# A change to a kernel

A Trainium2 kernel in Tile. Each change is traced through the code before it is run; then its result is given, and at the end why.

## The inputs

The reference program's inputs, by name, type and shape:

~~~text
x: float32 [1024, 512]
src: int32 [16384]
dst: int32 [16384]
L0_gnn_W: float32 [512, 512]
L0_gnn_b: float32 [512]
L0_gnn_diffusion_weights: float32 [4]
L0_ffn_router_w: float32 [64, 512]
L0_ffn_bias: float32 [64]
L0_ffn_shared_w_gate: float32 [2, 256, 512]
L0_ffn_shared_w_up: float32 [2, 256, 512]
L0_ffn_shared_w_down: float32 [2, 512, 256]
L0_ffn_w_gate: float32 [64, 256, 512]
L0_ffn_w_up: float32 [64, 256, 512]
L0_ffn_w_down: float32 [64, 512, 256]
L1_gnn_wc: float32 [512, 512]
L1_gnn_wn: float32 [512, 512]
L1_gnn_bias: float32 [512]
L1_ffn_gate_w: float32 [8, 512]
L1_ffn_w1: float32 [8, 256, 512]
L1_ffn_w2: float32 [8, 512, 256]
L1_ffn_w3: float32 [8, 256, 512]
L1_ffn_sw1: float32 [256, 512]
L1_ffn_sw2: float32 [512, 256]
~~~

## The kernel

This version passes the check below. Parts that the changes do not touch are left out, as marked.

~~~python
import math
from contextlib import ExitStack
import numpy as np
import concourse.bass as bass
import concourse.tile as tile
from concourse import mybir
from concourse.masks import make_identity
F32 = mybir.dt.float32
F16 = mybir.dt.float16
I32 = mybir.dt.int32
U32 = mybir.dt.uint32
AF = mybir.ActivationFunctionType
# ... lines 13 to 16 left out
P = 128
NTOK = 1024
D = 512
NT = 8
NE = 64
F = 256
CAP = 192
# ... lines 24 to 28 left out
XS = 16.0
WS = 64.0
PS = XS * WS
# ... lines 32 to 36 left out
class Kern:
    def __init__(self, tc, A, es, dbg=None):
        self.tc, self.nc, self.A, self.es, self.dbg = tc, tc.nc, A, es, dbg or {}
# ... lines 40 to 45 left out
    def setup(self):
        nc = self.nc
        self.cp = cp = self.pool("consts")
        self.sp = self.pool("small", bufs=4)
        pp = self.pool("psum", space=PSUM)
        self.bk = []
# ... lines 52 to 65 left out
        self.mhalf = cp.tile([P, 1], F32, name="mhalf")
        nc.vector.memset(self.mhalf, -0.5)
    def ln_stats(self, x):
        nc, sp = self.nc, self.sp
# ... lines 70 to 75 left out
        rs = sp.tile([P, 1], F32, name="ln_rs")
        nc.gpsimd.tensor_tensor(rs, ve, self.mhalf, ALU.pow)
        nb = sp.tile([P, 1], F32, name="ln_nb")
        nc.vector.scalar_tensor_tensor(nb, mv[:, 0:1], -1.0, rs, ALU.mult, ALU.mult)
        return rs, nb
    def ln_norm(self, out, x):
        rs, nb = self.ln_stats(x)
# ... lines 83 to 92 left out
    def split_w(self, wh, wl, w):
        nc = self.nc
        nc.scalar.activation(wh, w, AF.Copy, scale=WS)
        nc.vector.scalar_tensor_tensor(wl, w, WS, wh, ALU.mult, ALU.subtract)
# ... lines 97 to 115 left out
    def edges(self, gp, C):
        nc, A, tc = self.nc, self.A, self.tc
# ... lines 118 to 156 left out
        for g in range(NB // GB):
# ... lines 158 to 164 left out
            for b in range(g * GB, g * GB + GB, 2):
                bank = self.bk[2 + (b // 2) % 3]
# ... lines 167 to 196 left out
    def adjacency(self, gp, C, CT, B, rinv):
        nc, sp = self.nc, self.sp
        for j in range(NT):
            js = slice(j * P, (j + 1) * P)
# ... lines 201 to 205 left out
            for h in range(2):
                bank = self.bk[2 + (2 * j + h) % 4]
# ... lines 208 to 212 left out
    def edges_general(self, gp, C, flag):
# ... lines 214 to 216 left out
        with tc.If(nc.values_load(flag[0:1, 0:1], min_val=0, max_val=NEDGE) > 0):
            cd = self.dp.tile([P, NT, NTOK], F16, name="cd")
            src, dst = self.e0[:, :, 0], self.e0[:, :, 1]
# ... lines 220 to 252 left out
    def gnn0(self, xc, prefetch, x1_done):
        nc, A, tc = self.nc, self.A, self.tc
        with ExitStack() as left:
            ga = left.enter_context(tc.tile_pool(name="g0a", bufs=1))
            ch, cl = [ga.tile([P, NT, D], F16, name="ch0")], [ga.tile([P, NT, D], F16, name="cl0")]
            acc = ga.tile([P, NT, D], F32, name="acc")
            rs = ga.tile([P, NT, 2], F32, name="rs")
# ... lines 260 to 263 left out
            with tc.tile_pool(name="cnt", bufs=1, side="right") as cp:
                C = cp.tile([P, NT, NTOK], F16, name="C")
                with tc.tile_pool(name="edge", bufs=1, side="right") as ep:
                    self.flag = self.edges(ep, C)
                    W = ep.tile([P, 4, D], F32, name="W")
# ... lines 269 to 273 left out
                    for i in range(NT):
# ... lines 275 to 278 left out
                        bank = self.bk[6 + i % 2]
# ... lines 280 to 300 left out
            def step(k, i):
                a, b = k % 2, (k + 1) % 2
                ts = slice(i * P, (i + 1) * P)
                bank = self.bk[i % (4 if k < 2 else 3)]
                for j in range(NT):
                    nc.tensor.matmul(bank, B[:, j, ts], ch[a][:, j], start=(j == 0), stop=False)
                    nc.tensor.matmul(bank, B[:, j, ts], cl[a][:, j], start=False, stop=(j == NT - 1))
                if k < 2:
                    nc.scalar.activation(ch[b][:, i], bank, AF.Copy, scale=rinv[:, i:i + 1])
                    nc.vector.scalar_tensor_tensor(cl[b][:, i], bank, rinv[:, i:i + 1], ch[b][:, i],
                                                   ALU.mult, ALU.subtract)
                nc.vector.scalar_tensor_tensor(acc[:, i], bank, wr[:, k, i:i + 1], acc[:, i], ALU.mult, ALU.add)
                if k == 2:
                    nc.vector.scalar_tensor_tensor(xc[:, i], acc[:, i], 0.0, xc[:, i], ALU.max, ALU.add)
            with tc.tile_pool(name="g0c", bufs=1) as gc:
                ch.append(gc.tile([P, NT, D], F16, name="ch1"))
                cl.append(gc.tile([P, NT, D], F16, name="cl1"))
                for k in range(2):
                    for i in range(NT):
                        step(k, i)
            rp = self.rp.enter_context(tc.tile_pool(name="route", bufs=1, side="right"))
            for i in range(NT):
                step(2, i)
                x1_done(rp, i)
    def moe_persist(self, mp):
        self.nE = mp.tile([1, NE], I32, name="nE")
        self.idg = mp.tile([P, 2, NE], I32, name="idg")
        self.ids = mp.tile([P, 2, NE], I32, name="ids")
        self.G = mp.tile([P, 2, NE], F32, name="G")
        self.moe_consts(mp)
    def moe_setup(self, mp):
        nc, A = self.nc, self.A
        self.xs = self.dp.tile([NTOK, 2 * D], F16, name="xs")
        rw = mp.tile([P, 4, NE], F32, name="rw")
        nc.scalar.dma_start(rw, A["router"].rearrange("(c p) n -> p c n", p=P))
        self.rwh = mp.tile([P, 4, NE], F16, name="rwh")
        self.rwl = mp.tile([P, 4, NE], F16, name="rwl")
        self.split_w(self.rwh, self.rwl, rw)
        self.rb = self.bias_row(mp, "rb", A["rbias"])
        self.ioE = mp.tile([P, NE, TOPK], F16, name="ioE")
        nc.gpsimd.iota(self.ioE, pattern=[[1, NE], [0, TOPK]], base=0, channel_multiplier=0,
                       allow_small_or_imprecise_dtypes=True)
        self.ioC = mp.tile([P, CAP, TOPK], F16, name="ioC")
        nc.gpsimd.iota(self.ioC, pattern=[[1, CAP], [0, TOPK]], base=0, channel_multiplier=0,
                       allow_small_or_imprecise_dtypes=True)
        self.eq = mp.tile([P, NT, NE, TOPK], F16, name="eq")
    def moe_consts(self, mp):
        nc = self.nc
        self.tri = mp.tile([P, P], F16, name="tri")
        nc.gpsimd.memset(self.tri, 0.0)
        nc.gpsimd.affine_select(self.tri, self.tri, pattern=[[-1, P]], compare_op=ALU.is_ge, fill=1.0,
                                base=0, channel_multiplier=1)
        self.tid = mp.tile([P, NT], F32, name="tid")
        nc.gpsimd.iota(self.tid, pattern=[[P, NT]], base=1, channel_multiplier=1,
                       allow_small_or_imprecise_dtypes=True)
# ... lines 356 to 362 stand in the diff
        mv = sp.tile([P, 2], F32, name="ln_mv")
        nc.vector.bn_aggr(mv, st)
        ve = sp.tile([P, 1], F32, name="ln_ve")
        nc.vector.tensor_scalar(ve, mv[:, 1:2], 1e-5, 1.0 / (XS * XS), ALU.add, ALU.mult)
        rs = sp.tile([P, 1], F32, name="ln_rs")
# ... lines 368 to 373 stand in the diff
    def route(self, rp, x, i):
        nc, sp = self.nc, self.sp
        ts = slice(i * P, (i + 1) * P)
        xr = rp.tile([P, 2 * D], F16, name="xr", bufs=2)
        scr = rp.tile([P, D], F32, name="scr", bufs=2)
        self.ln_rows(x, xr, scr)
        nc.sync.dma_start(self.xs[ts, :], xr)
        tb = self.bk[4].bitcast(F16)
        for q in range(8):
            nc.tensor.transpose(tb[:, q * P:(q + 1) * P], xr[:, q * P:(q + 1) * P], self.id16)
        nc.scalar.activation(self.xT[:, :, ts], tb.rearrange("p (q n) -> p q n", q=8), AF.Copy)
        bank = self.bk[3 + 2 * (i % 2)]
        lg = bank[:, 0:NE]
# ... lines 387 to 392 left out
        nc.vector.tensor_scalar(nm, m8[:, 0:1], -1.0 / PS, None, ALU.mult)
        ex = sp.tile([P, NE], F32, name="ex", bufs=2)
        zs = sp.tile([P, 1], F32, name="zs")
        nc.scalar.activation(ex, lg, AF.Exp, bias=nm, scale=1.0 / PS, accum_out=zs)
# ... lines 397 to 403 left out
        nc.vector.tensor_tensor(eq, self.ioE, bc(idf.unsqueeze(1), [P, NE, TOPK]), ALU.is_equal)
        pre = bank[:, NE:2 * NE]
        for t in range(i + 1):
            for k in range(TOPK):
                nc.tensor.matmul(pre, self.tri if t == i else self.ones, self.eq[:, t, :, k],
# ... lines 409 to 413 left out
        nc.vector.tensor_scalar(p6, e8[:, :TOPK], rz, 1e-9, ALU.mult, ALU.add, accum_out=ps)
# ... lines 415 to 421 left out
        nc.vector.tensor_tensor(gl, g6, gh, ALU.subtract)
        R = rp.tile([P, 3, NE, TOPK], F16, name="R", bufs=2)
        nc.vector.tensor_scalar(R[:, 0], eq, self.tid[:, i:i + 1], None, ALU.mult)
        nc.gpsimd.tensor_tensor(R[:, 1], eq, bc(gh.unsqueeze(1), [P, NE, TOPK]), ALU.mult)
        nc.gpsimd.tensor_tensor(R[:, 2], eq, bc(gl.unsqueeze(1), [P, NE, TOPK]), ALU.mult)
        t0 = rp.tile([P, NE, TOPK], F16, name="t0", bufs=2)
# ... lines 428 to 434 left out
        for k in range(TOPK):
# ... lines 436 to 439 left out
            nc.tensor.matmul(self.bk[7][:CAP - P, :3 * NE].rearrange("p (r e) -> p r e", r=3), OS[:, P:, k], rr,
# ... lines 441 to 443 left out
    def lists(self, rp):
        nc = self.nc
        cn = self.bk[5][:, 2 * NE:3 * NE]
        for t in range(NT):
            for k in range(TOPK):
                nc.tensor.matmul(cn, self.ones, self.eq[:, t, :, k], start=(t == 0 and k == 0),
                                 stop=(t == NT - 1 and k == TOPK - 1))
        nc.vector.tensor_copy(self.nE, cn[0:1, :])
        for h in range(2):
            n = P if h == 0 else CAP - P
            b = self.bk[6 + h][:n, :]
            nc.vector.tensor_scalar(self.idg[:n, h], b[:, :NE], 1.0, 0.0, ALU.subtract, ALU.max)
            z = rp.tile([P, NE], F32, name="z", bufs=2)
            nc.vector.tensor_scalar(z[:n], b[:, :NE], 0.0, self.dump[:n, h:h + 1], ALU.is_equal, ALU.mult)
            nc.vector.scalar_tensor_tensor(self.ids[:n, h], z[:n], -1.0, b[:, :NE], ALU.add, ALU.add)
            g = rp.tile([P, NE], F32, name="g", bufs=2)
            nc.scalar.activation(g[:n], b[:, NE:2 * NE], AF.Copy)
            nc.vector.tensor_tensor(g[:n], g[:n], b[:, 2 * NE:3 * NE], ALU.add)
            nc.vector.tensor_scalar(self.G[:n, h], g[:n], 1.0 / (1024.0 * PS), None, ALU.mult)
    def acc_init(self, pool):
        nc = self.nc
        self.acc = [self.dp.tile([NTOK + CAP, D], F32, name=f"acc{k}") for k in range(2)]
        zero = pool.tile([P, 2 * D], F32, name="wf0", bufs=WF[0])[:, :D]
        nc.vector.memset(zero, 0.0)
        for a in self.acc:
            for i in range(NT):
                nc.sync.dma_start(a[i * P:(i + 1) * P, :], zero)
            nc.sync.dma_start(a[NTOK:NTOK + P, :], zero)
            nc.sync.dma_start(a[NTOK + P:NTOK + CAP, :], zero[:CAP - P])
    def shared_early(self, ep, xc, todo):
        nc = self.nc
        for q, (s, i) in enumerate(todo):
            bank, y = self.bk[q % 2], self.bk[2]
            x = [self.xT[:, c, i * P:(i + 1) * P] for c in range(8)]
            for k in range(2):
                o = bank[:, k * 2 * P:(k + 1) * 2 * P]
                self.gu_mm([o[:, :P], o[:, P:]], self.W[(0, NE + s), k], x, P)
            sg = ep.tile([P, 2 * P], F32, name="sge")
            nc.scalar.activation(sg, bank[:, :2 * P], AF.Silu, scale=1.0 / PS)
            h32 = ep.tile([P, 2 * P], F32, name="h32e")
            nc.vector.scalar_tensor_tensor(h32, bank[:, 2 * P:], XS / PS, sg, ALU.mult, ALU.mult)
            hh = ep.tile([P, 2 * P], F16, name="hhe")
            nc.vector.tensor_copy(hh, h32)
            hl = ep.tile([P, 2 * P], F16, name="hle")
            nc.gpsimd.tensor_tensor(hl, h32, hh, ALU.subtract)
            v = lambda t: [t[:, f * P:f * P + P] for f in range(2)]
            self.down_mm(y, v(hh), v(hl), self.W[(0, NE + s), 2])
            nc.vector.scalar_tensor_tensor(xc[:, i], y, 0.5 / PS, xc[:, i], ALU.mult, ALU.add)
    def wstart(self):
# ... lines 493 to 499 stand in the diff
                    self.wload(k)
    def wload(self, k):
        if not self.queue[k] or (self.hold and self.queue[k][0][0] in (1, "sw")):
            self.held.append(k)
            return
        a, e = key = self.queue[k].pop(0)
        if a in (0, 1):
            src = self.A[f"w{a}e"][e, :, k * 1024:k * 1024 + 1024]
        else:
            src = self.A[a][:, e * 1024:e * 1024 + 1024]
        wf = self.wp.tile([P, 1024], F32, name=f"wf{k}", bufs=WF[k])
# ... lines 511 to 520 stand in the diff
                self.wconv((0, NE + s), k, [pool.tile([P, 1024], F16, name=f"s{h}{s}{k}") for h in "hl"])
    def wcn_conv(self, q):
        d = [self.sh.tile([P, 1024], F16, name=f"s{h}0{q}") for h in "hl"]
        self.wconv(("wcn", q), q % 2, d)
    def wresume(self):
        held, self.hold, self.held = self.held, False, []
        for k in held:
            self.wload(k)
    def gu_mm(self, outs, w, xts, n):
        wh, wl = w
        for f in range(2):
            for c in range(4):
                s = slice(c * F + f * P, c * F + f * P + P)
                self.mm3(outs[f], wh[:, s], wl[:, s], xts[c], xts[4 + c], c == 0, c == 3)
    def down_mm(self, y, hh, hl, w):
        wh, wl = w
        for f in range(2):
            d = slice(f * D, f * D + D)
            self.nc.tensor.matmul(y, hh[f], wh[:, d], start=f == 0, stop=False)
            self.nc.tensor.matmul(y, hh[f], wl[:, d], start=False, stop=False)
            self.nc.tensor.matmul(y, hl[f], wh[:, d], start=False, stop=f == 1)
    def gather_tiles(self, pool):
        self.GL, self.xas, self.xbs = 4, [], []
        for n, l, m in ((P, self.xas, self.GL), (CAP - P, self.xbs, self.GL - 1)):
            for k in range(m):
                t = pool.tile([n, 2 * D], F16, name=f"x{n}_{k}", bufs=1)
                self.nc.vector.memset(t, 0.0)
                l.append(t)
    def moe(self, ep, xc, units, L):
        nc, tc = self.nc, self.tc
        final = "out" in L
        NU = len(units)
        order = [e for kind, e in units if kind == "e"]
        nxt = {e: order[k + 1] if k + 1 < len(order) else None for k, e in enumerate(order)}
        xas, xbs, GL = self.xas, self.xbs, self.GL
        W, lay = self.W, L["layer"]
        XG, XR, XT, SG, H, Y = {}, {}, {}, {}, {}, {}
# ... lines 558 to 561 left out
        def expert(fn):
            def f(u, *a):
                kind, e = unit(u)
                if kind == "e":
                    fn(u, e, *a)
            return f
        def anyunit(fn):
            def f(u, *a):
                kind, e = unit(u)
                if kind:
                    fn(u, kind, e, *a)
# ... lines 573 to 576 left out
        def pieces(u):
# ... lines 578 to 587 left out
            while not todo and extra and len(out) < 3:
                key, k = extra[0]
# ... lines 590 to 597 left out
            NV[u] = nc.tensor.value_load(L["nE"][0:1, e:e + 1], min_val=0, max_val=NTOK)
        @expert
        def countp(u, e):
            NP[u] = nc.gpsimd.value_load(L["nE"][0:1, e:e + 1], min_val=0, max_val=NTOK)
# ... lines 602 to 613 left out
        ROWS = self.dbg.get("rows", ((32, 64, 96, P), (32, 64)))
        COLS = self.dbg.get("cols", (64, 96, P, 160, CAP))
        def rows(v, fa, fc):
# ... lines 617 to 620 left out
        def gather(u, e):
            k, j = order.index(e) % GL, order.index(e) % (GL - 1)
            def one(t, h, n):
                self.T(("gath", u), nc.gpsimd.indirect_dma_start(
                    out=t[:n], out_offset=None, in_=L["xs"],
                    in_offset=bass.IndirectOffsetOnAxis(ap=L["idg"][:n, h, e:e + 1], axis=0)))
            rows(NP[u], lambda n: one(xas[k], 0, n), lambda n: one(xbs[j], 1, n))
            XG[u] = (xas[k], xbs[j])
        @expert
        def gatherx(u, e):
            if not final:
                return
            k = order.index(e) % 2
            def one(t, h, n):
                nc.gpsimd.indirect_dma_start(
                    out=t[:n], out_offset=None, in_=L["base"],
                    in_offset=bass.IndirectOffsetOnAxis(ap=L["idg"][:n, h, e:e + 1], axis=0))
            rows(NP[u], lambda n: one(xras[k], 0, n), lambda n: one(xrbs[k], 1, n))
            XR[u] = (xras[k], xrbs[k])
# ... lines 640 to 654 left out
        def evacC(u, e):
            t = XT[u][:, :, P:]
            v = tb[:, :512].rearrange("p (q n) -> p q n", q=8)
            with tc.If(NA[u] > P) as c:
                nc.scalar.activation(t, v, AF.Copy)
            with c.Else():
                nc.scalar.activation(t[:, :, :1], v[:, :, :1], AF.Copy)
        @anyunit
        def gate_up(u, kind, e):
            banks = self.bk[2 * (u % 2):2 * (u % 2) + 2]
# ... lines 665 to 671 stand in the diff
            def body(n):
                for b, w in zip(banks, ws):
                    self.gu_mm([b[:, f * m:f * m + n] for f in range(2)], w, [t[:, :n] for t in x], n)
            if kind == "s":
                body(P)
                return
            tiers(NV[u], COLS, body)
        @anyunit
        def silu(u, kind, e):
            bg = self.bk[2 * (u % 2)]
            n = 2 * CAP if kind == "e" else 2 * P
            sg = ep.tile([P, 2 * CAP], F32, name="sg")
            fn = AF.Gelu if final and kind == "s" else AF.Silu
            self.T(("silu", u), nc.scalar.activation(sg[:, :n], bg[:, :n], fn, scale=1.0 / PS))
            SG[u] = sg
        @anyunit
        def hprod(u, kind, e):
            bu = self.bk[2 * (u % 2) + 1]
            n = 2 * CAP if kind == "e" else 2 * P
            if final and kind == "s":
                sg = SG.pop(u)
                hh = ep.tile([P, 2 * CAP], F16, name="hh", bufs=3)
                nc.vector.tensor_scalar(hh[:, :n], sg[:, :n], XS, None, ALU.mult)
                hl = ep.tile([P, 2 * CAP], F16, name="hl", bufs=3)
                nc.vector.scalar_tensor_tensor(hl[:, :n], sg[:, :n], XS, hh[:, :n], ALU.mult, ALU.subtract)
                H[u] = (hh, hl)
                return
            h32 = ep.tile([P, 2 * CAP], F32, name="h32")
            self.T(("h32", u), nc.vector.scalar_tensor_tensor(h32[:, :n], bu[:, :n], XS / PS, SG.pop(u)[:, :n],
                                                              ALU.mult, ALU.mult))
            hh = ep.tile([P, 2 * CAP], F16, name="hh", bufs=3)
# ... lines 703 to 705 left out
        def hlow(u, kind, e):
            if final and kind == "s":
                return
            h32, hh = H[u]
            n = 2 * CAP if kind == "e" else 2 * P
            hl = ep.tile([P, 2 * CAP], F16, name="hl", bufs=3)
            eng = nc.gpsimd if kind == "e" else nc.vector
            self.T(("hl", u), eng.tensor_tensor(hl[:, :n], h32[:, :n], hh[:, :n], ALU.subtract))
            H[u] = (hh, hl)
        @anyunit
# ... lines 716 to 722 stand in the diff
        def downC(u, e):
            hh, hl = H.pop(u)
            w = W.pop(((lay, e), 2))
            y = self.bk[5][:CAP - P]
            v = lambda t: [t[:, f * CAP + P:f * CAP + CAP] for f in range(2)]
            with tc.If(NV[u] > P) as c:
                self.down_mm(y, v(hh), v(hl), w)
# ... lines 730 to 733 left out
        def yout(u, kind, e):
            if kind == "s":
                i = e[1]
                sc = 1.0 if final else 0.5
                nc.vector.scalar_tensor_tensor(xc[:, i], self.bk[4], sc / PS, xc[:, i], ALU.mult, ALU.add)
                if final:
                    nc.sync.dma_start(L["base"][i * P:(i + 1) * P, :], xc[:, i])
                return
            ys = ep.tile([P, D], F32, name="ys0", bufs=3)
            if final:
                nc.vector.scalar_tensor_tensor(ys, self.bk[4], 1.0 / PS, XR[u][0], ALU.mult, ALU.add)
            else:
                self.T(("ys", u), nc.scalar.activation(ys, self.bk[4], AF.Copy, scale=L["G"][:, 0, e:e + 1]))
            Y[u] = ys
        @expert
        def youtC(u, e):
            ys = ycs[order.index(e) % 2]
            g = 1.0 / PS if final else L["G"][:CAP - P, 1, e:e + 1]
            with tc.If(NA[u] > P) as c:
                nc.scalar.activation(ys, self.bk[5][:CAP - P], AF.Copy, scale=g)
            with c.Else():
                nc.scalar.activation(ys[:, :1], self.bk[5][:CAP - P, :1], AF.Copy, scale=g)
            Y[u] = (Y[u], ys)
        @expert
        def scatter(u, e):
            k = order.index(e)
            def one(a, ys, h, n):
                off = bass.IndirectOffsetOnAxis(ap=L["ids"][:n, h, e:e + 1], axis=0)
                if final:
                    nc.gpsimd.indirect_dma_start(out=L["out"], out_offset=off, in_=ys[:n], in_offset=None,
                                                 bounds_check=NTOK - 1, oob_is_err=False)
                    return
                self.T(("scat", u), nc.gpsimd.indirect_dma_start(
                    out=self.acc[a % 2], out_offset=off, in_=ys[:n], in_offset=None, compute_op=ALU.add))
            ya, yc = Y.pop(u)
            def onec(n):
                if final:
                    nc.gpsimd.tensor_tensor(yc[:n], yc[:n], XR[u][1][:n], ALU.add)
                one(k + 1, yc, 1, n)
            rows(NP[u], lambda n: one(k, ya, 0, n), onec)
        xts, ycs, xras, xrbs = [], [], [], []
        if final:
            for k in range(2):
                for n, l in ((P, xras), (CAP - P, xrbs)):
                    t = ep.tile([n, D], F32, name=f"r{n}_{k}", bufs=1)
                    nc.gpsimd.memset(t, 0.0)
                    l.append(t)
        for k in range(2):
            xts.append(ep.tile([P, 8, CAP], F16, name=f"xt{k}", bufs=1))
            ycs.append(ep.tile([CAP - P, D], F32, name=f"yc{k}", bufs=1))
        hook, tail = L.get("hook", lambda u: None), L.get("tail", lambda u: None)
        for u in range(GL):
            countp(u)
            gather(u)
        count(0)
        counta(0)
        counta(1)
        trans(0)
        transC(0)
        evac(0)
        evacC(0)
        count(1)
        for u in range(NU + 3):
            count(u + 2)
            counta(u + 2)
            trans(u + 1)
            down(u - 2)
# ... lines 801 to 811 stand in the diff
                    silu(u)
                if e[0] == "wcn":
                    self.wcn_conv(e[1])
                else:
                    self.wconv(e, q)
            if len(todo_now) < 3:
                silu(u)
            hprod(u)
            hlow(u - 1)
            countp(u + GL)
            gather(u + GL)
            gatherx(u - 1)
            scatter(u - 2)
            tail(u)
    def counts(self, gp):
        nc = self.nc
        cps = self.bk[5]
        for i in range(NT):
            for j in range(NT):
                nc.tensor.matmul(cps[:, i:i + 1], self.CT[:, j, i * P:(i + 1) * P], self.ones[:, 0:1],
                                 start=(j == 0), stop=(j == NT - 1))
        ct = gp.tile([P, NT], F32, name="ct")
        nc.vector.tensor_tensor(ct, cps[:, :NT], self.cres, ALU.add)
        nc.vector.reciprocal(self.cinv, ct)
        nc.vector.tensor_scalar(self.cinv, self.cinv, 1.0 / CS, None, ALU.mult)
    def gnn1_init(self, sc):
        self.sc = sc
        self.b1 = sc.tile([P, D], F32, name="b1")
        self.nc.sync.dma_start(self.b1, self.A["b1"].partition_broadcast(P))
        self.g1 = {}
    def g1_load(self, i):
# ... lines 843 to 845 left out
        self.g1["a", i] = t
    def g1_x(self, xc, i):
        nc = self.nc
        x, t = xc[:, i], self.g1.pop(("a", i))
        (nc.vector if i < 2 else nc.gpsimd).tensor_tensor(x, x, t[:, :D], ALU.add)
        nc.vector.tensor_tensor(x, x, t[:, D:], ALU.add)
        xn = self.sc.tile([P, D], F32, name="scr", bufs=2)
        self.ln_norm(xn, x)
        self.g1["n", i] = xn
    def g1_t(self, i):
        xn, bank = self.g1.pop(("n", i)), self.bk[6 + i % 2]
        for c in range(4):
            self.nc.tensor.transpose(bank[:, c * P:(c + 1) * P], xn[:, c * P:(c + 1) * P], self.id32)
    def g1_split(self, i):
        nc = self.nc
        v = self.bk[6 + i % 2].rearrange("p (c n) -> p c n", c=4)
        xh, xl = [self.sc.tile([P, 4, P], F16, name=f"xT{h}1", bufs=2) for h in "hl"]
        nc.scalar.activation(xh, v, AF.Copy, scale=XS)
        nc.vector.scalar_tensor_tensor(xl, v, XS, xh, ALU.mult, ALU.subtract)
        self.g1["x", i] = xh, xl
    def g1_mm(self, xc, i):
        xh, xl = self.g1.pop(("x", i))
        for o, q in zip(self.bk[2 * (i % 2):], (0, 2)):
            for c in range(4):
                wh, wl = [w[:, c % 2 * D:c % 2 * D + D] for w in self.W[("wcn", q + c // 2), c // 2]]
                self.mm3(o, xh[:, c], xl[:, c], wh, wl, c == 0, c == 3)
        self.nc.gpsimd.tensor_tensor(xc[:, i], xc[:, i], self.b1, ALU.add)
    def g1_out(self, xc, i):
        nc = self.nc
        if i % 2 == 0:
            n = [f"s{h}1{i // 2}" if i < 6 else f"b{h}" for h in "hl"]
            p = self.sh if i < 6 else self.sc
            self.g1["b", i // 2] = [p.tile([P, 2 * D], F16, name=m) for m in n]
        al, be = self.bk[2 * (i % 2)], self.bk[2 * (i % 2) + 1]
        bh, bl = self.beta(i)
        nc.vector.scalar_tensor_tensor(xc[:, i], al, 1.0 / PS, xc[:, i], ALU.mult, ALU.add)
        nc.scalar.activation(bh, be, AF.Copy, scale=CS / PS)
        nc.vector.scalar_tensor_tensor(bl, be, CS / PS, bh, ALU.mult, ALU.subtract)
    def beta(self, j):
        return [t[:, j % 2 * D:j % 2 * D + D] for t in self.g1["b", j // 2]]
    def g1_step(self, xc, s):
        ok = lambda i: 0 <= i < NT
        if s == -2:
            for i in range(3):
                self.g1_load(i)
        if ok(s + 1):
            self.g1_t(s + 1)
        if ok(s):
            self.g1_mm(xc, s)
        if ok(s - 1):
            self.g1_out(xc, s - 1)
        if ok(s + 1):
            self.g1_split(s + 1)
        if ok(s + 2):
# ... lines 900 to 914 stand in the diff
        with tc.If(nc.values_load(self.flag[0:1, 0:1], min_val=0, max_val=NEDGE) > 0):
            for i in range(NT):
                r = gp.tile([P, NTOK], F16, name="xr", bufs=2)
                nc.sync.dma_start(r, self.resid[:, i])
                tb = self.bk[7].bitcast(F16)
                for j in range(NT):
                    nc.tensor.transpose(tb[:, j * P:(j + 1) * P], r[:, j * P:(j + 1) * P], self.id16)
                rT = gp.tile([P, NTOK], F16, name="xr", bufs=2)
                nc.vector.tensor_copy(rT, tb)
                bank = self.bk[6]
                for j in range(NT):
                    for q, b in enumerate(self.beta(j)):
                        nc.tensor.matmul(bank, rT[:, j * P:(j + 1) * P], b, start=j + q == 0, stop=j + q == NT)
                nc.vector.scalar_tensor_tensor(xc[:, i], bank, self.cinv[:, i:i + 1], xc[:, i], ALU.mult, ALU.add)
    def ffn1_setup(self, mp):
        nc, A = self.nc, self.A
        self.xs1 = self.dp.tile([NTOK, 2 * D], F16, name="xs1")
        self.base1 = self.dp.tile([NTOK, D], F32, name="base1")
        rw = mp.tile([P, 4, 8], F32, name="rw1")
        nc.sync.dma_start(rw, A["router1"].rearrange("(c p) n -> p c n", p=P))
        self.rw1 = (mp.tile([P, 4, 8], F16, name="rw1h"), mp.tile([P, 4, 8], F16, name="rw1l"))
        self.split_w(*self.rw1, rw)
        self.eq1 = mp.tile([P, NT, 8], F16, name="eq1")
        self.sl1 = mp.tile([P, NT], F32, name="sl1")
        self.R1 = mp.tile([P, NT, 8], F16, name="R1")
        self.nE1 = mp.tile([P, 8], I32, name="nE1")
# ... lines 941 to 950 stand in the diff
        nc, xr, tb = self.nc, self.g1.pop(("r", i)), self.bk[4].bitcast(F16)
        for q in range(8):
            nc.tensor.transpose(tb[:, q * P:(q + 1) * P], xr[:, q * P:(q + 1) * P], self.id16)
        nc.scalar.activation(self.xT[:, :, i * P:(i + 1) * P], tb.rearrange("p (q n) -> p q n", q=8), AF.Copy)
    def r1_logits(self, i):
        nc, sp = self.nc, self.sp
# ... lines 957 to 963 left out
        nc.vector.max(m8, ls)
        i8 = sp.tile([P, 8], U32, name="i8")
        nc.vector.max_index(i8, m8, ls)
        idf = sp.tile([P, 1], F32, name="idf1")
        nc.vector.tensor_copy(idf, i8[:, 0:1])
        nc.vector.tensor_scalar(self.eq1[:, i], self.iota[:, :8], idf, None, ALU.is_equal)
# ... lines 970 to 976 stand in the diff
        nc.vector.scalar_tensor_tensor(t0, pre, 1.0, self.eq1[:, i], ALU.mult, ALU.mult,
                                       accum_out=self.sl1[:, i:i + 1])
        OS = self.sc.tile([P, CAP], F16, name="OS1", bufs=2)
# ... lines 980 to 986 stand in the diff
            mx = sp.tile([P, 1], F32, name="mx1")
            nc.vector.tensor_reduce(mx, cn, AX.X, ALU.max)
            nc.vector.tensor_copy(self.most1, mx)
    def r1_lists(self, i):
        nc, OS = self.nc, self.g1.pop(("s", i))
        nc.tensor.matmul(self.bk[6][:, :8], OS[:, :P], self.R1[:, i], start=i == 0, stop=i == NT - 1)
        nc.tensor.matmul(self.bk[7][:CAP - P, :8], OS[:, P:], self.R1[:, i], start=i == 0, stop=i == NT - 1)
        if i == NT - 1:
            for h, b in enumerate((self.bk[6][:, :8], self.bk[7][:CAP - P, :8])):
# ... lines 996 to 1009 stand in the diff
        z = sp.tile([P, 8], F32, name="z1")
        nc.vector.tensor_scalar(z[:n], b, 0.0, self.dump[:n, h:h + 1], ALU.is_equal, ALU.mult)
# ... lines 1012 to 1025 stand in the diff
        v = nc.values_load(self.most1[0:1, 0:1], min_val=0, max_val=NTOK)
        with tc.If(v > CAP):
            lo = rp.tile([P, 1], F32, name="lo1")
            nc.vector.memset(lo, float(CAP))
            with tc.For_i(0, 7, 1) as _:
                for i in range(NT):
                    s = sp.tile([P, 1], F32, name="sr")
                    nc.vector.tensor_tensor(s, self.sl1[:, i:i + 1], lo, ALU.subtract)
# ... lines 1034 to 1036 left out
                idg = rp.tile([P, 8], I32, name="idgr")
                ids = rp.tile([P, 8], I32, name="idsr")
                self.list1(idg, ids, self.bk[6][:, :8], 0)
                for e in range(8):
                    w = []
                    for k in range(3):
                        wf = rp.tile([P, 1024], F32, name="wfr")
                        nc.sync.dma_start(wf, L["w"][e, :, k * 1024:k * 1024 + 1024])
                        wh = rp.tile([P, 1024], F16, name=f"whr{k}")
                        wl = rp.tile([P, 1024], F16, name=f"wlr{k}")
                        self.split_w(wh, wl, wf)
                        w.append((wh, wl))
                    xg = rp.tile([P, 2 * D], F16, name="xgr")
                    xb = rp.tile([P, D], F32, name="xbr")
                    for t, src in ((xg, L["xs"]), (xb, L["base"])):
                        nc.gpsimd.indirect_dma_start(out=t, out_offset=None, in_=src,
                                                     in_offset=bass.IndirectOffsetOnAxis(ap=idg[:, e:e + 1], axis=0))
# ... lines 1054 to 1061 left out
                    nc.scalar.activation(sg, self.bk[0][:, :2 * P], AF.Silu, scale=1.0 / PS)
                    h32 = rp.tile([P, 2 * P], F32, name="h32r")
                    nc.vector.scalar_tensor_tensor(h32, self.bk[1][:, :2 * P], XS / PS, sg, ALU.mult, ALU.mult)
                    hh = rp.tile([P, 2 * P], F16, name="hhr")
                    hl = rp.tile([P, 2 * P], F16, name="hlr")
                    nc.vector.tensor_copy(hh, h32)
                    nc.vector.tensor_tensor(hl, h32, hh, ALU.subtract)
                    v2 = lambda t: [t[:, f * P:f * P + P] for f in range(2)]
                    self.down_mm(self.bk[2], v2(hh), v2(hl), w[2])
                    ys = rp.tile([P, D], F32, name="ysr")
                    nc.vector.scalar_tensor_tensor(ys, self.bk[2], 1.0 / PS, xb, ALU.mult, ALU.add)
                    nc.gpsimd.indirect_dma_start(
                        out=L["out"], out_offset=bass.IndirectOffsetOnAxis(ap=ids[:, e:e + 1], axis=0), in_=ys,
                        in_offset=None, bounds_check=NTOK - 1, oob_is_err=False)
                nc.vector.tensor_scalar(lo, lo, float(P), None, ALU.add)
def build(tc, A, dbg=None):
    nc = tc.nc
    with ExitStack() as es:
        K = Kern(tc, A, es, dbg)
        K.setup()
        K.dp = K.pool("dram", space=DRAM)
        main = K.pool("main")
        xc = main.tile([P, NT, D], F32, name="xc")
        for i in range(NT):
            nc.scalar.dma_start(xc[:, i], A["x"][i * P:(i + 1) * P, :])
        K.cres = main.tile([P, NT], F32, name="cres")
        nc.vector.memset(K.cres, 0.0)
        K.cinv = main.tile([P, NT], F32, name="cinv")
# ... lines 1090 to 1092 left out
        K.ctd = K.dp.tile([P, NT, NTOK], F16, name="ctd")
        shx = es.enter_context(ExitStack())
        K.rp = es.enter_context(ExitStack())
        def prefetch():
# ... lines 1097 to 1099 left out
            K.sh = shx.enter_context(tc.tile_pool(name="sh", bufs=1, side="right"))
            K.xT = K.sh.tile([P, 8, NTOK], F16, name="xT")
            K.shared_conv(K.sh)
            K.moe_setup(K.rp.enter_context(tc.tile_pool(name="rc", bufs=1, side="right")))
        K.gnn0(xc, prefetch, lambda rp, i: K.route(rp, xc[:, i], i))
        K.wq = K.pool("wq")
        L0 = dict(layer=0, nE=K.nE, idg=K.idg, ids=K.ids, G=K.G, xs=K.xs)
        for e, k in ((0, 0), (0, 1), (1, 0), (1, 1), (0, 2)):
            K.wconv((0, e), k)
        n0, n1, n2 = K.dbg.get("ns", (8, 4, 4))
        todo = [(0, i) for i in range(NT)] + [(1, i) for i in range(NT)]
        gx = es.enter_context(ExitStack())
        K.gather_tiles(gx.enter_context(tc.tile_pool(name="gx", bufs=1)))
        with tc.tile_pool(name="se", bufs=2) as se:
            K.shared_early(se, xc, todo[:n0])
# ... lines 1115 to 1118 left out
        for e in range(NE):
            units.append(("e", e))
            if mid and e % (56 // n1) == 56 // n1 - 1:
                units.append(("s", mid.pop(0)))
        units += [("s", q) for q in todo[n0 + n1:]]
        es.enter_context(tc.manual_schedule())
        L0["extra"] = [(("wcn", q), q % 2) for q in range(4)]
        off = len(units) + K.dbg.get("off", 1)
        L0["tail"] = lambda u: K.g1_step(xc, u - off) if u - off >= -2 else None
        with tc.tile_pool(name="ep", bufs=2) as ep:
            K.moe(ep, xc, units, L0)
# ... lines 1130 to 1136 stand in the diff
                K.wresume()
# ... lines 1138 to 1148 stand in the diff
        with tc.tile_pool(name="ep1", bufs=2) as ep:
            K.moe(ep, xc, [("s", ("g", i)) for i in range(NT)] + [("e", e) for e in range(8)], L1)
        with tc.tile_pool(name="rest", bufs=1) as rp:
            K.ffn1_rest(rp)
def host(inputs):
    g = {k: np.asarray(v) for k, v in inputs.items()}
    a = {}
    a["x"] = g["x"]
    a["edges"] = np.concatenate([np.stack([g["src"], g["dst"]], 1).astype(np.int32, copy=False),
# ... lines 1158 to 1162 left out
    a["rbias"] = g["L0_ffn_bias"].reshape(1, NE)
# ... lines 1164 to 1166 left out
    lay = lambda w: w.transpose(0, 2, 1).reshape(w.shape[0], -1, P, w.shape[1]).transpose(0, 2, 1, 3).reshape(
        w.shape[0], P, -1)
    a["w0e"] = np.concatenate([lay(wg), lay(wu), lay(wd)], 2)
    a["wcn"] = np.concatenate([lay(g[k].T[None])[0] for k in ("L1_gnn_wc", "L1_gnn_wn")], 1)
    a["b1"] = g["L1_gnn_bias"].reshape(D)
    a["router1"] = np.ascontiguousarray(g["L1_ffn_gate_w"].T)
    a["w1e"] = np.concatenate([lay(g["L1_ffn_w1"]), lay(g["L1_ffn_w3"]), lay(g["L1_ffn_w2"])], 2)
    a["sw"] = np.concatenate([lay(g["L1_ffn_sw1"][None])[0], lay(g["L1_ffn_sw2"][None])[0]], 1)
    return a
def kernel(**inputs):
# ... lines 1177 to 1179 left out
    arrays, A = {}, {}
    for name, a in host(inputs).items():
        arrays[f"in_{name}_dram"] = a
        A[name] = nc.dram_tensor(f"in_{name}_dram", a.shape, mybir.dt.from_np(a.dtype), kind="ExternalInput").ap()
    A["o"] = nc.dram_tensor("out_0_dram", (NTOK, D), F32, kind="ExternalOutput").ap()
    with tile.TileContext(nc, schedule_with_timeline_sim=True) as tc:
        build(tc, A)
    r = run_bass_kernel_spmd(nc, [arrays], core_ids=[0])
    return r.results[0]["out_0_dram"]
~~~

## The check

Each version is built for the chip and then run in the instruction-level simulator with its race detector on. The run must end, and the outputs must be finite and agree with the reference within bounds. A version can fail by a data race, a semaphore race, a deadlock, NaN or inf, wrong values, a read of memory that it has not written, or a refusal by the build. The simulator fills memory that was never written with NaN and refuses most reads of bytes that still belong to an earlier tile. Tile gives a tile its slot at its first write; tiles of one tag take their slots in the order in which the code first writes them, while other ready work may be reordered; a deadlock over slots is found when the kernel is built.

## Change 1, to the kernel above

~~~diff
--- before.py
+++ after.py
@@ -356,7 +356,7 @@
         self.dump = mp.tile([P, 2], F32, name="dump")
         nc.gpsimd.iota(self.dump, pattern=[[P, 2]], base=NTOK + 1, channel_multiplier=1,
                        allow_small_or_imprecise_dtypes=True)
-    def ln_rows(self, x, xr, scr):
+    def ln_scaled(self, x):
         nc, sp = self.nc, self.sp
         st = sp.tile([P, 6], F32, name="ln_st")
         nc.vector.bn_stats(st, x)
@@ -368,6 +368,10 @@
         nc.gpsimd.tensor_tensor(rs, ve, self.mhalf, ALU.pow)
         nb = sp.tile([P, 1], F32, name="ln_nb")
         nc.vector.scalar_tensor_tensor(nb, mv[:, 0:1], -1.0, rs, ALU.mult, ALU.mult)
+        return rs, nb
+    def ln_rows(self, x, xr, scr, stats=None):
+        nc = self.nc
+        rs, nb = stats or self.ln_scaled(x)
         nc.scalar.activation(xr[:, :D], x, AF.Identity, bias=nb, scale=rs)
         nc.scalar.activation(scr, x, AF.Identity, bias=nb, scale=rs)
         nc.gpsimd.tensor_tensor(xr[:, D:], scr, xr[:, :D], ALU.subtract)
@@ -493,7 +497,7 @@
         e0, e1 = [(0, e) for e in (NE, NE + 1, *range(NE))], [(1, e) for e in range(8)]
         self.queue = [e0 + [("wcn", 0), ("wcn", 2)] + e1, e0 + [("wcn", 1), ("wcn", 3)] + e1,
                       e0 + [("sw", 0), ("sw", 1)] + e1]
-        self.raw, self.W, self.held, self.hold = {}, {}, [], True
+        self.raw, self.W, self.low, self.held, self.hold = {}, {}, [], [], True
         for n in range(max(WF)):
             for k in range(3):
                 if n < WF[k]:
@@ -511,10 +515,19 @@
         self.nc.sync.dma_start(wf, src)
         self.raw[key, k] = wf
     def wconv(self, key, k, dst=None):
+        self.wconv_hi(key, k, dst)
+        self.wconv_lo()
+    def wconv_hi(self, key, k, dst=None):
         wh, wl = dst or [self.wq.tile([P, 1024], F16, name=f"w{h}{k}", bufs=WQ[k]) for h in "hl"]
-        self.split_w(wh, wl, self.raw.pop((key, k)))
+        self.nc.scalar.activation(wh, self.raw[key, k], AF.Copy, scale=WS)
         self.W[key, k] = (wh, wl)
-        self.wload(k)
+        self.low.append((key, k))
+    def wconv_lo(self):
+        for key, k in self.low:
+            wh, wl = self.W[key, k]
+            self.nc.vector.scalar_tensor_tensor(wl, self.raw.pop((key, k)), WS, wh, ALU.mult, ALU.subtract)
+            self.wload(k)
+        self.low = []
     def shared_conv(self, pool):
         for s in range(2):
             for k in range(3):
@@ -665,7 +678,7 @@
             if kind == "s":
                 s, i = e
                 x = [self.xT[:, q, i * P:(i + 1) * P] for q in range(8)]
-                ws, m = ([W["sw", 0]] if final else [W[(0, NE + s), k] for k in range(2)]), P
+                ws, m = ([W[("sw", 0), 2]] if final else [W[(0, NE + s), k] for k in range(2)]), P
             else:
                 x = [XT[u][:, q] for q in range(8)]
                 ws, m = [W.pop(((lay, e), k)) for k in range(2)], CAP
@@ -716,7 +729,7 @@
         def down(u, kind, e):
             hh, hl = H[u]
             m = CAP if kind == "e" else P
-            w = W[(lay, e), 2] if kind == "e" else W["sw", 1] if final else W[(0, NE + e[0]), 2]
+            w = W[(lay, e), 2] if kind == "e" else W[("sw", 1), 2] if final else W[(0, NE + e[0]), 2]
             v = lambda t: [t[:, f * m:f * m + P] for f in range(2)]
             self.down_mm(self.bk[4], v(hh), v(hl), w)
         @expert
@@ -801,11 +814,11 @@
             transC(u + 1)
             downC(u - 2)
             gate_up(u)
-            hook(u)
             evac(u + 1)
             yout(u - 2)
             youtC(u - 2)
             evacC(u + 1)
+            hook(u)
             todo_now = pieces(u)
             for k, (e, q) in enumerate(todo_now):
                 if k == 2:
@@ -900,15 +913,15 @@
             self.g1_x(xc, s + 2)
         if s > -2 and ok(s + 4):
             self.g1_load(s + 4)
-    def gamma(self, xc, i):
+    def gamma(self, xc, i, js):
         nc = self.nc
         ts = slice(i * P, (i + 1) * P)
-        bank = self.bk[i % 4]
-        for j in range(NT):
+        bank = self.bk[i % 3]
+        for j in js:
             for q, b in enumerate(self.beta(j)):
                 nc.tensor.matmul(bank, self.CT[:, j, ts], b, start=j + q == 0, stop=j + q == NT)
     def gamma_out(self, xc, i):
-        self.nc.vector.scalar_tensor_tensor(xc[:, i], self.bk[i % 4], self.cinv[:, i:i + 1], xc[:, i],
+        self.nc.vector.scalar_tensor_tensor(xc[:, i], self.bk[i % 3], self.cinv[:, i:i + 1], xc[:, i],
                                             ALU.mult, ALU.add)
     def gnn1_resid(self, gp, xc):
         nc, tc = self.nc, self.tc
@@ -941,10 +954,10 @@
         self.most1 = mp.tile([P, 1], I32, name="most1")
         self.idg1 = mp.tile([P, 2, 8], I32, name="idg1")
         self.ids1 = mp.tile([P, 2, 8], I32, name="ids1")
-    def r1_norm(self, x, i):
+    def r1_norm(self, x, i, stats):
         xr = self.sc.tile([P, 2 * D], F16, name="xr", bufs=2)
         scr = self.sc.tile([P, D], F32, name="scr", bufs=2)
-        self.ln_rows(x, xr, scr)
+        self.ln_rows(x, xr, scr, stats)
         self.nc.sync.dma_start(self.xs1[i * P:(i + 1) * P, :], xr)
         self.g1["r", i] = xr
     def r1_trans(self, i):
@@ -970,7 +983,7 @@
         nc.vector.tensor_scalar(self.R1[:, i], self.eq1[:, i], self.tid[:, i:i + 1], None, ALU.mult)
     def r1_slots(self, i):
         nc, sp = self.nc, self.sp
-        pre = self.bk[5][:, 8:16]
+        pre = self.bk[3][:, 8:16]
         for t in range(i + 1):
             nc.tensor.matmul(pre, self.tri if t == i else self.ones, self.eq1[:, t], start=(t == 0), stop=(t == i))
         t0 = sp.tile([P, 8], F32, name="t01")
@@ -980,7 +993,7 @@
         nc.vector.tensor_scalar(OS, self.iota[:, :CAP], self.sl1[:, i:i + 1], None, ALU.is_equal)
         self.g1["s", i] = OS
         if i == NT - 1:
-            cn = self.bk[5][:, 16:24]
+            cn = self.bk[3][:, 16:24]
             for t in range(NT):
                 nc.tensor.matmul(cn, self.ones, self.eq1[:, t], start=(t == 0), stop=(t == NT - 1))
             nc.vector.tensor_copy(self.nE1, cn)
@@ -996,14 +1009,23 @@
                 self.list1(self.idg1[:, h], self.ids1[:, h], b, h)
     def g1_route(self, xc, g):
         ok = lambda i: 0 <= i < NT
+        def stage(lag, f):
+            for i in (g - lag, g - lag - 1):
+                if ok(i) and (i == g - lag) == (i < NT - 1):
+                    f(i)
+        stage(5, self.r1_lists)
+        stage(4, self.r1_slots)
+        stage(3, self.r1_logits)
+        if ok(g - 1):
+            self.r1_norm(xc[:, g - 1], g - 1, self.g1.pop(("ln", g - 1)))
+        self.prefetch1()
         if ok(g):
-            self.gamma(xc, g)
-        for lag, f in ((5, self.r1_lists), (4, self.r1_slots), (3, self.r1_logits), (2, self.r1_trans)):
-            if ok(g - lag):
-                f(g - lag)
+            self.gamma(xc, g, range(NT // 2))
+        stage(2, self.r1_trans)
         if ok(g):
+            self.gamma(xc, g, range(NT // 2, NT))
             self.gamma_out(xc, g)
-            self.r1_norm(xc[:, g], g)
+            self.g1["ln", g] = self.ln_scaled(xc[:, g])
     def list1(self, idg, ids, b, h):
         nc, sp, n = self.nc, self.sp, b.shape[0]
         nc.vector.tensor_scalar(idg[:n], b, 1.0, 0.0, ALU.subtract, ALU.max)
@@ -1012,14 +1034,14 @@
         nc.vector.scalar_tensor_tensor(ids[:n], z[:n], -1.0, b, ALU.add, ALU.add)
     def ffn1_prefetch(self, sw):
         todo = [("sw", q) for q in range(2)] + [((1, e), k) for e in range(max(WQ)) for k in range(3) if e < WQ[k]]
-        def step(n):
+        def step(n=1):
+            self.wconv_lo()
             for _ in range(min(n, len(todo))):
                 key, k = todo.pop(0)
                 if key == "sw":
-                    self.wconv((key, k), 2, [sw.tile([P, 1024], F16, name=f"sw{h}{k}") for h in "hl"])
-                    self.W["sw", k] = self.W.pop(((key, k), 2))
+                    self.wconv_hi((key, k), 2, [sw.tile([P, 1024], F16, name=f"sw{h}{k}") for h in "hl"])
                 else:
-                    self.wconv(key, k)
+                    self.wconv_hi(key, k)
         return step
     def ffn1_rest(self, rp):
         nc, tc, sp, L = self.nc, self.tc, self.sp, self.L1
@@ -1130,7 +1152,7 @@
         x2p = K.pool("x2p")
         K.CT = K.sh.tile([P, NT, NTOK], F16, name="xT")
         K.xT = x2p.tile([P, 8, NTOK], F16, name="xT1")
-        prefetch1 = K.ffn1_prefetch(x2p)
+        K.prefetch1 = K.ffn1_prefetch(x2p)
         for s in range(len(units) + 3 - off, NT + 1):
             K.g1_step(xc, s)
             if s == 4:
@@ -1138,11 +1160,10 @@
                 for j in range(NT):
                     nc.sync.dma_start(K.CT[:, j], K.ctd[:, j])
             if s > 4:
-                prefetch1(1)
+                K.prefetch1()
         K.gnn1_resid(K.sc, xc)
         for g in range(NT):
             K.g1_route(xc, g)
-            prefetch1(1)
         shx.close()
         L1 = K.L1 = dict(layer=1, w=A["w1e"], nE=K.nE1, idg=K.idg1, ids=K.ids1, xs=K.xs1, base=K.base1, out=A["o"])
         L1["hook"] = lambda u: K.g1_route(xc, NT + u)
~~~

### Trace

1. The hunks in order.
 - `ln_rows` is split. `ln_scaled` makes `rs, nb` from the `sp` tags `ln_st`, `ln_mv`, `ln_ve`, `ln_rs`, `ln_nb`. `ln_rows` takes optional `stats`.
 - `wstart` adds `self.low = []`.
 - `wconv` becomes `wconv_hi` (ScalarE) plus `wconv_lo` (VectorE and `wload`).
 - `gate_up` and `down` read `W[("sw", 0), 2]` and `W[("sw", 1), 2]`.
 - `hook(u)` moves from after `gate_up(u)` to after `evacC(u + 1)`.
 - `gamma` takes a range `js`. Its bank becomes `bk[i % 3]`, also in `gamma_out`.
 - `r1_norm` takes `stats`.
 - `r1_slots` moves `pre` and `cn` from `bk[5]` to `bk[3]`.
 - `g1_route` is rewritten with `stage`. The norm of tile i moves to g = i+1, and a prefetch step moves inside.
 - `ffn1_prefetch` calls `wconv_lo` first, then `wconv_hi`.
 - In `build`, `prefetch1` becomes `K.prefetch1`.

2. `ln_rows` and its statistics. `route` passes no `stats`, so `stats or self.ln_scaled(x)` computes them as before. In `g1_route(g)` the last line stores `self.g1["ln", g]`, and `g1_route(g+1)` pops it for `r1_norm`. Could another `ln_rs` or `ln_nb` take the slot in between? The pool `small` has `bufs=4`, and the next `ln_scaled` comes at the end of g+1, after the activations that read the pair. At g = 0, `ok(-1)` is false. At g = 8, `("ln", 7)` exists. `xc[:, 7]` is still unchanged then: its next printed write is `yout(7)` at u = 9. Closed.

3. The weight split. `wconv_hi` reads `self.raw[key, k]` and leaves it in the dict; `wconv_lo` pops it, writes `wl` and calls `wload`. A plain `wconv` does both at once. Is every deferred `wl` written before its reader? `("sw", 0)` is converted at s = 5, and its low half is written by the step at s = 6. `("sw", 1)` has its high half at s = 6 and its low half at s = 7. Both precede `gate_up(0)`. The names agree: `self.W[key, k]` with key `("sw", 0)` and k = 2 is what `gate_up` reads. The four steps s = 5..8 and eight route steps make 12 conversions, as before, and the hook at u = 0 flushes whatever high half the step at g = 7 left. If that is a `(1, e)` weight, its first reader is no earlier than `gate_up(8)`. The value of `WQ` is left out, but 12 steps are the same number as before. Nothing fails here.

4. Banks of gamma. For g = 0..7, gamma uses bk 0, 1, 2, 0, 1, 2, 0, 1. The group is opened by j = 0, q = 0 and closed by j + q == 8, that is j = 7, q = 1. Between the halves stands only `stage(2, self.r1_trans)`, which writes `bk[4]`. The Trainium skill says a first matmul clears the written bits of its own 2 KiB bank in the quadrants it writes, so a transpose into `bk[4]` leaves the open group alone. `gamma_out` follows the second half and reads the same bank. Closed.

5. `bk[3]` for the slots. Inside `moe` the hook runs while `gate_up(u)` on an odd u takes `self.bk[2:4]`. Does it overwrite `pre` or `cn`? For final shared units `ws` has one entry, so `zip(banks, ws)` writes only `bk[2]`, and the final shared branch of `hprod` does not read `bu`. Experts start at u = 8. `bk[3]` is free for u = 0..7. The bank of `r1_logits` is in left-out lines; nothing is concluded about it.

6. The moved hook and `bk[4]`. `down(u - 2)` writes `bk[4]`, and `yout(u - 2)` reads it. At u = 2, `down(0)` writes, `yout(0)` reads, and only then does the hook transpose into `bk[4]` and copy to `xT`. In the old position a transpose at u ≥ 2 would have destroyed the result of `down` before `yout`; the new position avoids that. Closed by the order `yout(u - 2)` ... `hook(u)`.

7. The `stage` schedule, by hand. The condition is `ok(i) and (i == g - lag) == (i < NT - 1)`, with i in (g − lag, g − lag − 1).
 - lag 2, g = 8: i = 6 gives True == True, so it runs. i = 5 gives False == True, so it is skipped.
 - lag 2, g = 9: i = 7 gives True == False, skipped. i = 6 gives False == True, skipped.
 - lag 2, g = 10: i = 8 is not ok. i = 7 gives False == False, so it runs.
 Tiles 0..6 run at i + lag, and tile 7 at 7 + lag + 1. Tile 7 therefore has norm at g = 8, transposes at 10, logits at 11, slots at 12 and lists at 13. Within g the stages run lists first, so each consumes the product of an earlier g. Internally the pipeline agrees. `gate_up(7)` reads `xT` at u = 7, after the hook of u = 2. Closed for the shared units.

8. Are the lists ready for the gathers? The hook is `lambda u: K.g1_route(xc, NT + u)`, so g = 12 is u = 4 and g = 13 is u = 5. The units of layer 1 are eight `("s", ("g", i))`, then eight experts, so expert 0 is unit 8. `GL` comes from `self.GL = 4`. The loop does `countp(u + GL)` and `gather(u + GL)`, so unit 8 is gathered in iteration u = 4.

9. Iteration u = 4. `hook(4)` calls `g1_route(xc, 12)`. `stage(5, self.r1_lists)` takes i = 7, True == False, skipped, then i = 6, False == True, skipped. No lists run. `stage(4, self.r1_slots)` runs i = 7 through its second candidate and writes `nE1`, so `countp(8)` has its count. `gather(8)` then builds its indirect DMA with `ap=L["idg"][:n, h, e:e + 1]`, which is `self.idg1`.

10. Who writes `idg1`? `ffn1_setup` only allocates it, with no memset among the printed lines around it. The write is `self.list1(self.idg1[:, h], self.ids1[:, h], b, h)`, under `if i == NT - 1` in `r1_lists`, hence at g = 13, u = 5. That is one iteration after the first gather. Before the change, `ok(g - 5)` ran i = 7 at g = 12, and `hook(4)` came ahead of `gather(8)` in the body. The old margin was exactly zero iterations, and the extra lag for tile 7 exceeds it.

11. Can a scheduler repair this? By itself Tile draws this read no dependency on a write that stands later in the code; here the read is traced first and the write becomes a later one to wait for it. Nor does the runtime `If` in `rows` help: the access to `idg1` is traced in its bodies. The tier bodies are partly left out, but each calls `one` with this same offset. Expert 1 is unit 9, gathered at u = 5 after the hook, so it is sound. Only expert 0 is hit.

12. Scatters: `scatter(8)` is in iteration u = 10 and reads `ids1`, written by then. `gatherx(8)` at u = 9 uses `idg1` and `base1`, both ready; `yout(7)` precedes it in that iteration.

13. Weighing. The certain fault is `gather(8)` at u = 4 reading `idg1` before its only printed write at u = 5. The tile has no earlier write and, by the slot rule, not even a slot of its own. Wrong rows would be a consequence, but the read comes first. The forecast is a read of memory that was never written.

Verdict before the run: it reads memory that it has not written, or goes out of bounds (chance of passing: 5 in 100).

### Result

The version read memory that it had not written, or went out of bounds.

~~~text
RuntimeError: Attempt to read data for sbuf tensor idg1_138 (id: 29) accessed memory that's uninitialized
~~~

## Trying a fix

Steps 9 and 10 found this fault: the message's `idg1_138` is `self.idg1`, read by `gather(8)` at u = 4 before its write at u = 5. The message's id 29 adds nothing. A repair must bring tile 7's lists back to g = 12.

~~~diff
--- before.py
+++ after.py
@@ -1011,7 +1011,6 @@
         ok = lambda i: 0 <= i < NT
         def stage(lag, f):
-            for i in (g - lag, g - lag - 1):
-                if ok(i) and (i == g - lag) == (i < NT - 1):
-                    f(i)
+            if ok(g - lag):
+                f(g - lag)
         stage(5, self.r1_lists)
         stage(4, self.r1_slots)
~~~

Tile 7 now has its norm at g = 8, then transposes at 9, logits at 10, slots at 11 and lists at 12, so `hook(4)` writes `idg1` before `gather(8)`. Its transposes fall at u = 1, before `down(0)` takes `bk[4]`; its slots at u = 3 find `bk[3]` unused. The remaining risk lies in the unprinted bank of `r1_logits`, and in later code that the first failure hid from the simulator. Chance of passing: 86 in 100.

The patched version passed the check.

The patched version passed, though it was not run on a chip: `idg1` is now written at u = 4 before `gather(8)` reads it. The patch cures the fault and gives up only tile 7's extra step, so its later stages are no longer one step further off. "A repair must bring tile 7's lists back to g = 12" is false: issuing the first gather after `hook(5)` would also order the write first. The pass does not show which bank `r1_logits` uses.

## Why change 1 failed

In unrolled code, the read-after-write dependency that Tile draws by itself comes only from a write that stands earlier in the code; without a manual dependency, a read traced first does not wait for a write that comes later. This comes from code order, and the runs bear it out. Before the change, `hook(4)` stood ahead of `gather(u + GL)` in the same body and wrote the lists there.

A chip would be harmed too (not run): the gather would take row numbers from stale SBUF bytes.

The trace in hindsight. Steps 8 to 10 decided it, and the passing run of the patched version agrees. The failing result settles the doubt in step 11 about the runtime `If`: the read was reached.

Step 3 is false in "12 steps are the same number as before". `self.prefetch1()` now sits inside `g1_route`, which the hook also calls in `range(NU + 3)`, 19 more times with NU = 16. That is 4 + 8 + 19 = 31 calls against 12. The conversions are capped by `len(todo)`, which depends on the left-out `WQ`, so the printed code does not show whether their number changed.

Step 13's "not even a slot of its own" rests on the slot rule alone: the message does not show it. Step 5 left the bank of `r1_logits` open.

To carry over. When a stage of a pipeline is delayed, recount the iteration in which its product is written, here the one under `i == NT - 1`, against the earliest reader, including the reader's lead and its place in the loop body.
